# A change to a kernel

A Trainium2 kernel in Tile for eight cores. Each change is traced through the code before it is run; then its result is given, and at the end why.

## The inputs

From the reference program:

~~~python
kernel_name = 'mk_conv_preact_d1_conv_nchw512_r2_c320a2'
_drawn_inputs = setup_float32
def setup_float32(seed: int=0):
    np.random.seed(seed)
    _w = jnp.asarray
    def _rec_inputs():
        import jax
        import jax.numpy as jnp
        _gk = jax.random.key(0)
        x = -9.26e-05 + 0.9999 * jax.random.normal(jax.random.fold_in(_gk, 1), (32, 256, 48, 48), jnp.float32)
        return x
    x = _rec_inputs()
    def _L0_conv_setup():
        import jax, jax.numpy as jnp
        import numpy as np
        K = 3
        M = 4
        key = jax.random.key(0)
        ks = jax.random.split(key, 10)
        N, C, H, W = (32, 256, 48, 48)
        Cm = C // M
        P = 256
        sc = 0.05
        x = jax.random.normal(ks[0], (N, C, H, W), jnp.float32)
        Wc = jax.random.normal(ks[1], (Cm, C), jnp.float32) * sc
        bc = jax.random.normal(ks[2], (Cm,), jnp.float32) * sc
        Wkk = jax.random.normal(ks[3], (K * K,), jnp.float32) * sc
        bkk = jax.random.normal(ks[4], (K * K,), jnp.float32) * sc
        Wck = jax.random.normal(ks[5], (Cm, 2), jnp.float32) * sc
        bck = jax.random.normal(ks[6], (Cm,), jnp.float32) * sc
        b_ad = jax.random.normal(ks[7], (Cm,), jnp.float32) * sc
        Wf = jax.random.normal(ks[8], (P, Cm), jnp.float32) * sc
        bf = jax.random.normal(ks[9], (P,), jnp.float32) * sc
        return {'x': x, 'Wc': Wc, 'bc': bc, 'Wkk': Wkk, 'bkk': bkk, 'Wck': Wck, 'bck': bck, 'b_ad': b_ad, 'Wf': Wf, 'bf': bf}
    _L0_conv_all = _L0_conv_setup()
    _L0_conv_in = {k: v for k, v in _L0_conv_all.items() if k in ('Wc', 'bc', 'Wkk', 'bkk', 'Wck', 'bck', 'b_ad', 'Wf', 'bf')}
    del _L0_conv_all
    return {'x': x, 'L0_conv_Wc': _L0_conv_in['Wc'], 'L0_conv_bc': _L0_conv_in['bc'], 'L0_conv_Wkk': _L0_conv_in['Wkk'], 'L0_conv_bkk': _L0_conv_in['bkk'], 'L0_conv_Wck': _L0_conv_in['Wck'], 'L0_conv_bck': _L0_conv_in['bck'], 'L0_conv_b_ad': _L0_conv_in['b_ad'], 'L0_conv_Wf': _L0_conv_in['Wf'], 'L0_conv_bf': _L0_conv_in['bf']}
def setup_float32(seed=0):
    import zlib
    import numpy as np
    out = dict(_drawn_inputs(seed))
    spreads = {}
    factors = {'L0_conv_bc': 4.168,
     'L0_conv_Wkk': 64.0,
     'L0_conv_bkk': 8.0,
     'L0_conv_b_ad': 8.0,
     'L0_conv_bf': 4.329}
    for name, (base, spread) in spreads.items():
        noise = np.random.default_rng([zlib.crc32(name.encode()), seed]).standard_normal(out[name].shape)
        drawn = base * np.exp(spread * noise) if base else spread * noise
        out[name] = jnp.asarray(drawn.astype(out[name].dtype))
    for name, factor in factors.items():
        out[name] = (out[name] * factor).astype(out[name].dtype)
    return out
def setup_inputs():
    return {k: jnp.asarray(v).astype(jnp.bfloat16) for k, v in setup_float32(0).items()}
~~~

## The kernel

This version passes the check below.

~~~python
import ml_dtypes
import numpy as np
from concourse import mybir
from concourse.libnrt import (
    PhysicalAddress,
    get_dma_mask_from_physical,
    logical_to_physical_core_id,
)
BF = mybir.dt.bfloat16
F32 = mybir.dt.float32
ACT = mybir.ActivationFunctionType
ALU = mybir.AluOpType
AX = mybir.AxisListType
N_ARMS = 512
HW = 2304
W = 48
PR = 16
NP = 3
PN = PR * W
F_ROWS = [(0, 5), (5, 10), (10, 16), (16, 26), (26, 32), (32, 42), (42, 48)]
C_ROWS = [0, 10, 18, 26, 34, 42, 50]
NC = 6
ENGINES_PER_SEND = 8
def input_shard_spec():
    return {"x": (("core_a", "core_b", "hbm"), None, None, None)}
def _route(arm, rank):
    logical = arm.logical - arm.logical % 8 + rank
    phys = logical_to_physical_core_id(logical, arm.node_id_4, trn_type="TRN2")
    pa = PhysicalAddress.from_phys(phys, node_id=arm.node_id_4)
    mask = get_dma_mask_from_physical(arm.pa.phys, phys)
    if mask == 0xFFFF:
        mask = 0xFF00 if arm.logical % 8 == 3 else 0x00FF
    assert bin(mask).count("1") == ENGINES_PER_SEND
    return pa, mask
class Exchange:
    def __init__(self, tc, cc, land):
        self.tc, self.cc, self.land = tc, cc, land
        self.used = 0
        self.handed = {}
    def slot(self, p, k):
        tiles = self.land[p]
        return tiles[k % len(tiles)]
    def needs_credit(self, p, k):
        return k >= 2
    def sem(self):
        self.used += 1
        return self.cc.sems[self.used - 1]
    def step(self, k, src, peers, part, credits=(), first=False):
        cc = self.cc
        view = lambda t: t[:, :] if part is None else t[:, 2 * PN * part : 2 * PN * (part + 1)]
        arrived = {p: self.sem() for p in peers}
        for _, kk in credits:
            if kk not in self.handed:
                self.handed[kk] = self.sem()
        for arm in self.tc.SwitchCoreId([mybir.EngineType.Pool], n=N_ARMS):
            r = arm.logical % 8
            if r == 0:
                if first:
                    cc.wait_entry_barrier(synchronizes=[t[:] for ts in self.land.values() for t in ts])
                for q, kk in credits:
                    pa, mask = _route(arm, q)
                    cc.remote_sem_update(
                        self.handed[kk],
                        pid=pa.pnc,
                        routing_id=pa.rid,
                        dma_engine_mask=mask,
                        release=[self.slot(q, kk)[:]],
                    )
                for p in peers:
                    cc.wait_inc(arrived[p], ENGINES_PER_SEND, acquire=[view(self.slot(p, k))])
            elif r in peers:
                pa, mask = _route(arm, 0)
                if self.needs_credit(r, k) and not part:
                    cc.wait_inc(self.handed[k], ENGINES_PER_SEND, block_collective=True)
                cc.remote_dma(
                    view(self.slot(r, k)),
                    view(src),
                    remote_sem=arrived[r],
                    pid=pa.pnc,
                    routing_id=pa.rid,
                    dma_engine_mask=mask,
                )
def kernel(tc, ins, outs):
    with tc.manual_schedule():
        _kernel(tc, ins, outs)
def _kernel(tc, ins, outs):
    nc = tc.nc
    x, out = ins["x"], outs[0]
    xv = x.rearrange("n (p g) h w -> n p g (h w)", g=2)
    ov = out.rearrange("n (p g) h w -> n p g (h w)", g=2)
    ident_c = nc.inline_tensor(np.eye(128, dtype=ml_dtypes.bfloat16), name="c_ident")
    group_c = nc.inline_tensor(
        np.kron(np.eye(32), np.full((4, 4), 1.0 / (8 * HW))).astype(np.float32), name="c_group"
    )
    ones10_c = nc.inline_tensor(np.array([[1.0] * 10 + [0.0]], dtype=ml_dtypes.bfloat16), name="c_ones10")
    floor_c = nc.inline_tensor(np.array([[0.0]] * 10 + [[1.0]], dtype=np.float32), name="c_floor")
    with (
        tc.sbuf_pool(name="const", bufs=1) as cp,
        tc.sbuf_pool(name="landing", bufs=1) as lp,
        tc.sbuf_pool(name="work", bufs=2) as wp,
        tc.psum_pool(name="ps_f", bufs=2) as pf,
        tc.psum_pool(name="ps_y", bufs=2) as py,
        tc.psum_pool(name="ps_o", bufs=2) as po,
        tc.psum_pool(name="ps_s", bufs=2) as ps,
    ):
        xt = [cp.tile([128, 2 * HW], BF, name=f"xt{k}") for k in range(4)]
        def pieces(t):
            return t[:, :].rearrange("p (j g n) -> p j g n", j=NP, g=2)
        def load(k):
            for j in range(NP):
                nc.sync.dma_start(out=pieces(xt[k])[:, j, :, :], in_=xv[k][:, :, j * PN : (j + 1) * PN])
        load(0)
        col = lambda name: ins[name].rearrange("(p o) -> p o", o=1)
        row = lambda name: ins[name].rearrange("(o f) -> o f", o=1)
        ident = cp.tile([128, 128], BF, name="ident")
        group = cp.tile([128, 128], F32, name="group")
        wc = cp.tile([64, 256], BF, name="wc")
        wf = cp.tile([128, 2, 2, 64], BF, name="wf")
        bf_col = cp.tile([128, 2], BF, name="bf_col")
        wck = cp.tile([64, 2], BF, name="wck")
        cols = cp.tile([64, 2], BF, name="cols")
        brow = cp.tile([1, 128], BF, name="brow")
        ones10 = cp.tile([1, 11], BF, name="ones10")
        floor = cp.tile([11, 1], F32, name="floor")
        sel = cp.tile([11, 9], BF, name="sel")
        wsel = cp.tile([64, 2, 11], BF, name="wsel")
        nc.scalar.dma_start(out=ident[:], in_=ident_c[:, :])
        warm = cp.tile([1, 1], F32, name="warm")
        nc.vector.memset(warm[:], 0.0)
        nc.scalar.activation(warm[:], warm[:], ACT.Sqrt)
        nc.scalar.dma_start(out=wc[:], in_=ins["L0_conv_Wc"][:, :])
        nc.scalar.dma_start(out=group[:], in_=group_c[:, :])
        for d in range(2):
            nc.sync.dma_start(out=wf[:, :, d, :], in_=ins["L0_conv_Wf"].rearrange("(p g) c -> p g c", g=2))
        nc.sync.dma_start(out=bf_col[:], in_=ins["L0_conv_bf"].rearrange("(p g) -> p g", g=2))
        nc.gpsimd.dma_start(out=wck[:], in_=ins["L0_conv_Wck"][:, :])
        nc.gpsimd.dma_start(out=cols[:, 1:2], in_=col("L0_conv_bck"))
        nc.gpsimd.dma_start(out=sel[0:9, :], in_=ident_c[0:9, 0:9])
        nc.gpsimd.dma_start(out=sel[9:10, :], in_=row("L0_conv_Wkk"))
        nc.gpsimd.dma_start(out=sel[10:11, :], in_=row("L0_conv_bkk"))
        nc.gpsimd.memset(wsel[:], 0.0)
        nc.gpsimd.tensor_copy(wsel[:, 0, 0:9], wck[:, 1:2].to_broadcast([64, 9]))
        nc.gpsimd.tensor_copy(wsel[:, 0, 9:11], wck[:, 0:1].to_broadcast([64, 2]))
        nc.gpsimd.tensor_copy(wsel[:, 1, 10:11], cols[:, 1:2])
        nc.gpsimd.dma_start(out=brow[:, 0:64], in_=row("L0_conv_bc"))
        nc.gpsimd.dma_start(out=brow[:, 64:128], in_=row("L0_conv_bc"))
        nc.gpsimd.dma_start(out=ones10[:], in_=ones10_c[:, :])
        nc.gpsimd.dma_start(out=floor[:], in_=floor_c[:, :])
        nc.gpsimd.dma_start(out=cols[:, 0:1], in_=col("L0_conv_b_ad"))
        dummy = cp.tile([128, 512], BF, name="dummy")
        nc.vector.memset(dummy[:], 0.0)
        one = cp.tile([1, 1], BF, name="one")
        nc.vector.memset(one[:], 1.0)
        eps = cp.tile([128, 1], F32, name="eps")
        nc.vector.memset(eps[:], 1e-5)
        fpad = [cp.tile([128, 50, 50], BF, name=f"fpad{i}") for i in range(2)]
        wds = [cp.tile([128, 3, 128], BF, name=f"wd{i}") for i in range(2)]
        vvs = [cp.tile([128, 2, 11], BF, name=f"vv{i}") for i in range(2)]
        mvs = [cp.tile([128, 4, 2], F32, name=f"mv{i}") for i in range(2)]
        for t in fpad:
            nc.vector.memset(t[0:64, 0:50:49, :], 0.0)
            nc.vector.memset(t[64:128, 48:50, :], 0.0)
            nc.vector.memset(t[:, :, 0:50:49], 0.0)
        for t in wds:
            nc.vector.memset(t[64:128, :, 64:128], 0.0)
        for t in vvs:
            nc.vector.memset(t[:, :, 10:11], 0.0)
        for t in mvs:
            nc.vector.memset(t[:], 0.0)
        def warm_pe(n):
            pt = py.tile([128, 512], F32, name="py")
            for _ in range(n):
                nc.tensor.matmul(pt[:, 0:480], lhsT=dummy[:, 0:128], rhs=dummy[:, 0:480], start=True, stop=True)
        wct = cp.tile([128, 2, 2, 64], BF, name="wct")
        wft = cp.tile([128, 2, 128], BF, name="wft")
        fbias = cp.tile([128, 2], F32, name="fbias")
        rml = cp.tile([11, 3, 2, 64], BF, name="rml")
        rmu = cp.tile([11, 3, 64], BF, name="rmu")
        def setup_in():
            pt = ps.tile([128, 2, 64], BF, name="small")
            wcv = wc[:].rearrange("o (p g) -> o g p", g=2)
            for g in range(2):
                nc.tensor.transpose(pt[:, g, :], wcv[:, g, :], ident[0:64, 0:64])
            nc.scalar.copy(wct[:], pt[:].unsqueeze(2).to_broadcast([128, 2, 2, 64]))
        def setup_dyn():
            pw = ps.tile([11, 2, 64], F32, name="small")
            for j in range(2):
                nc.tensor.matmul(pw[:, j, :], lhsT=wsel[:, j, :], rhs=ident[0:64, 0:64], start=True, stop=True)
            w01 = cp.tile([11, 2, 64], F32, name="w01")
            nc.scalar.copy(w01[:], pw[:])
            tmp = cp.tile([11, 9, 64], F32, name="rtmp")
            nc.gpsimd.tensor_tensor(
                tmp[:],
                sel[:].unsqueeze(2).to_broadcast([11, 9, 64]),
                w01[:, 0:1, :].to_broadcast([11, 9, 64]),
                op=ALU.mult,
            )
            for dst, t0 in ((rml[:, :, 0, :], 0), (rml[:, :, 1, :], 6), (rmu[:], 3)):
                nc.gpsimd.tensor_tensor(
                    dst, tmp[:, t0 : t0 + 3, :], w01[:, 1:2, :].to_broadcast([11, 3, 64]), op=ALU.add
                )
        def setup_out():
            for g in range(2):
                pt = ps.tile([128, 128], BF, name="small")
                nc.tensor.transpose(pt[:], wf[:, g, :, :].rearrange("p d c -> p (d c)"), ident[:])
                nc.scalar.copy(wft[:, g, :], pt[:])
        def setup_fbias():
            pt = ps.tile([128, 2], F32, name="small")
            for g in range(2):
                nc.tensor.matmul(pt[:, g : g + 1], lhsT=wft[0:64, g, :], rhs=cols[:, 0:1], start=True, stop=True)
            nc.vector.tensor_tensor(fbias[:], pt[:], bf_col[:], op=ALU.add)
        land = {
            p: [lp.tile([128, 2 * HW], BF, name=f"land{p}_{i}") for i in range(2)]
            for p in range(1, 8)
        }
        class Image:
            def __init__(self, k):
                self.k, self.t, self.x = k, xt[k], pieces(xt[k])
                self.fp, self.wd, self.vv, self.mv = fpad[k % 2], wds[k % 2], vvs[k % 2], mvs[k % 2]
                self.m1 = wp.tile([128, NP, 2, 384], BF, name="m1", bufs=1)
                self.mt = wp.tile([128, 6 * 336], BF, name="mt", bufs=1)
                self.mx = wp.tile([128, NP, 2, 3], F32, name="mx")
                self.pf = {}
                self.py = {}
            def stat(self, j):
                if j == 0:
                    self.ps = ps.tile([128, 2, 96], F32, name="small")
                for i in range(8):
                    nc.tensor.matmul(
                        self.ps[:], lhsT=ident[:], rhs=self.x[:, j, :, i * 96 : (i + 1) * 96], start=j + i == 0, stop=j + i == 9
                    )
                junk = wp.tile([128, 2 * PN], BF, name="junk", bufs=1)
                a = 2 * PN * j
                n = PN if self.k == 0 and j == 1 else 2 * PN
                nc.scalar.activation(junk[:, :n], self.t[:, a : a + n], ACT.Square, accum_out=self.mv[:, j, 1:2])
                nc.vector.tensor_tensor(self.m1[:, j], self.x[:, j, :, 0:384], self.x[:, j, :, 384:768], op=ALU.max)
                if n == PN:
                    xs = self.t[:, a + n : a + 2 * n]
                    nc.vector.scalar_tensor_tensor(
                        self.mt[:, 0:n], xs, 1.0, xs, op0=ALU.mult, op1=ALU.mult, accum_out=self.mv[:, 3, 1:2]
                    )
            def sums_end(self):
                if self.k == 0:
                    nc.vector.tensor_reduce(self.mv[:, 2, 0:1], self.ps[:], axis=AX.XY, op=ALU.add)
                else:
                    nc.vector.tensor_reduce(self.mv[:, 0:2, 0], self.ps[:], axis=AX.X, op=ALU.add)
            def channel_sums(self):
                if self.k:
                    return self.mv[:, 0:2, 0]
                t = wp.tile([128, 2], F32, name="csum", bufs=1)
                nc.vector.tensor_reduce(t[:], self.ps[:], axis=AX.X, op=ALU.add)
                return t[:]
            def maxima(self, steps):
                m = lambda off, n: self.mt[:, off : off + 6 * n].rearrange("p (a n) -> p a n", a=6)
                lv = [self.m1[:].rearrange("p j g n -> p (j g) n"), m(0, 192), m(6 * 192, 96), m(6 * 288, 48)]
                for i in steps:
                    if i < 3:
                        n = 192 >> i
                        nc.vector.tensor_tensor(lv[i + 1], lv[i][:, :, 0:n], lv[i][:, :, n : 2 * n], op=ALU.max)
                    else:
                        nc.vector.tensor_reduce(
                            self.mx[:].rearrange("p j g b -> p (j g b)"),
                            lv[3].rearrange("p a (b w) -> p (a b) w", w=16),
                            axis=AX.X,
                            op=ALU.max,
                        )
            def scale(self):
                pg = ps.tile([128, 2], F32, name="small")
                js = (0, 1, 3, 2) if self.k == 0 else (0, 1, 2)
                for j in js:
                    nc.tensor.matmul(pg[:], lhsT=group[:], rhs=self.mv[:, j, :], start=j == 0, stop=j == 2)
                k0 = self.k == 0
                if k0:
                    setup_out()
                    warm_pe(6)
                    self.maxima(range(1, 2))
                gm = wp.tile([128, 2], F32, name="gm")
                nvar = wp.tile([128, 1], F32, name="nvar")
                rstd = wp.tile([128, 1], F32, name="rstd")
                nm = wp.tile([128, 2], BF, name="nm")
                nc.vector.tensor_copy(gm[:], pg[:])
                nc.vector.scalar_tensor_tensor(nvar[:], gm[:, 0:1], gm[:, 0:1], gm[:, 1:2], op0=ALU.mult, op1=ALU.subtract)
                nc.vector.tensor_scalar(nvar[:], nvar[:], 0.0, -1.0, op0=ALU.min, op1=ALU.mult)
                nc.scalar.activation(rstd[:], nvar[:], ACT.Sqrt, bias=eps[:])
                nc.vector.tensor_scalar(nm[:, 0:1], gm[:, 0:1], -1.0, None, op0=ALU.mult)
                csum = self.channel_sums()
                nc.vector.scalar_tensor_tensor(nm[:, 1:2], gm[:, 0:1], -1.0, nm[:, 0:1], op0=ALU.mult, op1=ALU.subtract)
                if not k0:
                    nc.vector.tensor_scalar(self.vv[:, :, 9], csum, 1.0 / HW, gm[:, 0:1], op0=ALU.mult, op1=ALU.subtract)
                nc.vector.reciprocal(rstd[:], rstd[:])
                self.ws = wp.tile([128, 2, 128], BF, name="ws")
                nc.vector.tensor_scalar(
                    self.ws[:].rearrange("p g c -> p (g c)"), wct[:].rearrange("p g d c -> p (g d c)"), rstd[:], None, op0=ALU.mult
                )
                if k0:
                    self.maxima(range(2, 3))
                    nc.vector.tensor_scalar(self.vv[:, :, 9], csum, 1.0 / HW, gm[:, 0:1], op0=ALU.mult, op1=ALU.subtract)
                    self.maxima(range(3, 4))
                nc.vector.tensor_scalar(
                    self.vv[:, :, 0:9].rearrange("p g (j b) -> p j g b", j=NP), self.mx[:], gm[:, 0:1], None, op0=ALU.subtract
                )
                self.nm = nm
            def start(self):
                pb = ps.tile([128, 1], F32, name="small")
                pgk = ps.tile([11, 128], F32, name="small")
                nc.tensor.matmul(pb[:], lhsT=brow[:], rhs=one[:], start=True, stop=False)
                nc.tensor.matmul(pgk[:], lhsT=ones10[:], rhs=brow[:], start=True, stop=False)
                for g in range(2):
                    for j in range(2):
                        nc.tensor.matmul(pb[:], lhsT=self.ws[:, g, :], rhs=self.nm[:, j : j + 1], start=False, stop=g + j == 2)
                self.f_mm(0)
                self.f_mm(1)
                for g in range(2):
                    nc.tensor.matmul(pgk[:], lhsT=self.vv[:, g, :], rhs=self.ws[:, g, :], start=False, stop=g == 1)
                self.fb = wp.tile([128, 1], F32, name="fb")
                nc.scalar.copy(self.fb[:], pb[:])
                self.gk = wp.tile([11, 128], BF, name="gk")
                nc.vector.tensor_scalar(self.gk[:], pgk[:], floor[:], None, op0=ALU.max)
                self.f_act(0)
                self.f_act(1, vector=True)
            def dyn(self):
                pl = ps.tile([128, 3, 128], F32, name="small")
                pu = ps.tile([128, 3, 64], F32, name="small")
                nc.tensor.matmul(pl[:].rearrange("p a b -> p (a b)"), lhsT=self.gk[:], rhs=rml[:].rearrange("p a b c -> p (a b c)"), start=True, stop=True)
                nc.tensor.matmul(pu[:].rearrange("p a b -> p (a b)"), lhsT=self.gk[:], rhs=rmu[:].rearrange("p a b -> p (a b)"), start=True, stop=True)
                nc.scalar.activation(self.wd[0:64, :, :], pl[0:64], ACT.Relu)
                nc.vector.tensor_scalar(self.wd[64:128, :, 0:64], pu[64:128], 0.0, None, op0=ALU.max)
            def f_mm(self, c):
                a, b = F_ROWS[c]
                j, n = a // PR, (b - a) * W
                o = (a - j * PR) * W
                pt = pf.tile([128, 480], F32, name="pf")
                for g in range(2):
                    nc.tensor.matmul(pt[:, :n], lhsT=self.ws[:, g, :], rhs=self.x[:, j, g, o : o + n], start=g == 0, stop=g == 1)
                self.pf[c] = pt
            def f_act(self, c, vector=False):
                a, b = F_ROWS[c]
                v = self.pf[c][:, : (b - a) * W].rearrange("p (r w) -> p r w", w=W)
                for h, up in ((slice(0, 64), 1), (slice(64, 128), 0)):
                    dst = self.fp[h, a + up : b + up, 1:49]
                    if vector:
                        nc.vector.tensor_scalar(dst, v[h], self.fb[h, :], 0.0, op0=ALU.add, op1=ALU.max)
                    else:
                        nc.scalar.activation(dst, v[h], ACT.Relu, bias=self.fb[h, :])
            def conv(self, c, fill=2):
                a, b = C_ROWS[c], C_ROWS[c + 1]
                pt = py.tile([128, 512], F32, name="py")
                for _ in range(fill):
                    nc.tensor.matmul(pt[:, 0:480], lhsT=dummy[:, 0:128], rhs=dummy[:, 0:480], start=True, stop=True)
                for s in range(3):
                    nc.tensor.matmul(pt[:, : (b - a) * W], lhsT=self.wd[:, s, :], rhs=self.fp[:, a:b, s : s + W], start=s == 0, stop=s == 2)
                self.py[c] = pt
            def y_act(self, c):
                a, b = C_ROWS[c], C_ROWS[c + 1]
                if c == 0:
                    self.yc = wp.tile([128, HW], BF, name="yc", bufs=1)
                lo, hi = max(a, 2), min(b, 48)
                pt = self.py[c]
                nc.scalar.copy(self.yc[0:64, a * W : hi * W], pt[0:64, 0 : (hi - a) * W])
                nc.scalar.copy(self.yc[64:128, (lo - 2) * W : (b - 2) * W], pt[64:128, (lo - a) * W : (b - a) * W])
            def finish(self, c):
                cs = slice(c * 384, (c + 1) * 384)
                for g in range(2):
                    pt = po.tile([128, 384], F32, name="po")
                    nc.tensor.matmul(pt[:], lhsT=wft[:, g, :], rhs=self.yc[:, cs], start=True, stop=True)
                    xs = self.x[:, c // 2, g, (c % 2) * 384 : (c % 2 + 1) * 384]
                    nc.vector.scalar_tensor_tensor(xs, pt[:], fbias[:, g : g + 1], xs, op0=ALU.add, op1=ALU.add)
        with tc.collective(
            replica_groups=[list(range(8))],
            shared_outs=[t[:] for ts in land.values() for t in ts],
            sems=7 * 12 + 3,
        ) as cc:
            ex = Exchange(tc, cc, land)
            pid = nc.sync.partition_id()
            def store(n, src, j, h=None):
                a, b = (0, PN) if h is None else (h * PN // 2, (h + 1) * PN // 2)
                nc.sync.dma_start(
                    out=ov[n][:, :, j * PN + a : j * PN + b], in_=pieces(src)[:, j, :, a:b], cond=pid == 0
                )
            P = (1, 4, 2, 5, 3, 6, 7)
            def sent(k, j):
                store(k, im.t, j, 1 if k + j == 0 else None)
                credits = [(p, k) for p in (1, 4, 2, 5, 3, 6, 7) if ex.needs_credit(p, k)]
                ex.step(k, im.t, P, j, credits=credits if j == 0 else [], first=k + j == 0)
                for p in P:
                    store(4 * p + k, ex.slot(p, k), j)
            im = Image(0)
            warm_pe(6)
            im.stat(0)
            im.stat(1)
            nc.vector.memset(xt[1][0:1, 0:1], 0.0)
            load(1)
            setup_dyn()
            setup_in()
            im.stat(2)
            im.maxima(range(1))
            im.sums_end()
            load(2)
            load(3)
            im.scale()
            im.start()
            warm_pe(2)
            im.dyn()
            im.conv(0, fill=0)
            im.f_mm(2)
            for k in range(4):
                nxt = Image(k + 1) if k < 3 else None
                last = nxt is None
                d = 1 if k == 0 else 0
                for c in range(NC):
                    im.y_act(c)
                    if c == 0:
                        im.f_act(2, vector=k == 0)
                        im.f_mm(3)
                        if k == 0:
                            setup_fbias()
                        im.finish(0)
                        im.f_act(3)
                        im.conv(1)
                        if k == 0:
                            store(0, im.t, 0, 0)
                        im.f_mm(4)
                    elif c == 1:
                        im.conv(2)
                        im.finish(1)
                        im.f_act(4)
                        im.f_mm(5)
                        im.f_act(5)
                    elif c == 2:
                        im.conv(3)
                        im.finish(2)
                        im.f_mm(6)
                    elif c == 3:
                        im.conv(4)
                        im.f_act(6)
                        if not (last or d):
                            nxt.scale()
                        im.finish(3)
                    elif c == 4:
                        im.conv(5)
                        if not last:
                            nxt.start() if not d else nxt.scale()
                        im.finish(4)
                    else:
                        if not last:
                            nxt.dyn() if not d else nxt.start()
                        im.finish(5)
                        if not last:
                            if d:
                                nxt.dyn()
                            nxt.f_mm(2)
                            nxt.conv(0)
                    if not last:
                        for j in ({1: (0,), 2: (1,), 3: (2,)} if d else {0: (0,), 1: (1, 2)}).get(c, ()):
                            nxt.stat(j)
                        if c == (3 if d else 1):
                            nxt.maxima(range(0, 2))
                            nxt.sums_end()
                            nxt.maxima(range(2, 4))
                    if c % 2:
                        sent(k, c // 2)
                im = nxt
~~~

## The check

Each version is built for the chip and then run in the instruction-level simulator with its race detector on. The run must end, and the outputs must be finite and agree with the reference within bounds. A version can fail by a data race, a semaphore race, a deadlock, NaN or inf, wrong values, a read of memory that it has not written, or a refusal by the build. The simulator fills memory that was never written with NaN and refuses most reads of bytes that still belong to an earlier tile. Tile gives a tile its slot at its first write; tiles of one tag take their slots in the order in which the code first writes them, while other ready work may be reordered; a deadlock over slots is found when the kernel is built.

## Change 1, to the kernel above

~~~diff
--- before.py
+++ after.py
@@ -21,6 +21,7 @@
 C_ROWS = [0, 10, 18, 26, 34, 42, 50]
 NC = 6
 ENGINES_PER_SEND = 8
+ORDER = (1, 4, 2, 5, 3, 6, 7)
 def input_shard_spec():
     return {"x": (("core_a", "core_b", "hbm"), None, None, None)}
 def _route(arm, rank):
@@ -37,18 +38,25 @@
         self.tc, self.cc, self.land = tc, cc, land
         self.used = 0
         self.handed = {}
+        self.arrived = {}
     def slot(self, p, k):
         tiles = self.land[p]
         return tiles[k % len(tiles)]
     def needs_credit(self, p, k):
         return k >= 2
+    def groups(self, k):
+        return tuple((p,) for p in ORDER) if k % 2 == 0 else ((1, 4), (2, 5), (3, 6, 7))
     def sem(self):
         self.used += 1
         return self.cc.sems[self.used - 1]
     def step(self, k, src, peers, part, credits=(), first=False):
         cc = self.cc
         view = lambda t: t[:, :] if part is None else t[:, 2 * PN * part : 2 * PN * (part + 1)]
-        arrived = {p: self.sem() for p in peers}
+        for group in self.groups(k):
+            key = (k % 2, part, group)
+            if key not in self.arrived:
+                self.arrived[key] = self.sem()
+        arrived = {p: (group, self.arrived[k % 2, part, group]) for group in self.groups(k) for p in group}
         for _, kk in credits:
             if kk not in self.handed:
                 self.handed[kk] = self.sem()
@@ -66,8 +74,12 @@
                         dma_engine_mask=mask,
                         release=[self.slot(q, kk)[:]],
                     )
-                for p in peers:
-                    cc.wait_inc(arrived[p], ENGINES_PER_SEND, acquire=[view(self.slot(p, k))])
+                for group in self.groups(k):
+                    cc.wait_inc(
+                        arrived[group[0]][1],
+                        ENGINES_PER_SEND * len(group),
+                        acquire=[view(self.slot(p, k)) for p in group],
+                    )
             elif r in peers:
                 pa, mask = _route(arm, 0)
                 if self.needs_credit(r, k) and not part:
@@ -75,7 +87,7 @@
                 cc.remote_dma(
                     view(self.slot(r, k)),
                     view(src),
-                    remote_sem=arrived[r],
+                    remote_sem=arrived[r][1],
                     pid=pa.pnc,
                     routing_id=pa.rid,
                     dma_engine_mask=mask,
@@ -368,7 +380,7 @@
         with tc.collective(
             replica_groups=[list(range(8))],
             shared_outs=[t[:] for ts in land.values() for t in ts],
-            sems=7 * 12 + 3,
+            sems=3 * 7 + 3 * 3 + 2,
         ) as cc:
             ex = Exchange(tc, cc, land)
             pid = nc.sync.partition_id()
@@ -377,10 +389,10 @@
                 nc.sync.dma_start(
                     out=ov[n][:, :, j * PN + a : j * PN + b], in_=pieces(src)[:, j, :, a:b], cond=pid == 0
                 )
-            P = (1, 4, 2, 5, 3, 6, 7)
+            P = ORDER
             def sent(k, j):
                 store(k, im.t, j, 1 if k + j == 0 else None)
-                credits = [(p, k) for p in (1, 4, 2, 5, 3, 6, 7) if ex.needs_credit(p, k)]
+                credits = [(p, k) for p in ORDER if ex.needs_credit(p, k)]
                 ex.step(k, im.t, P, j, credits=credits if j == 0 else [], first=k + j == 0)
                 for p in P:
                     store(4 * p + k, ex.slot(p, k), j)
~~~

### Trace

1. The diff, hunk by hunk.
   - `ORDER = (1, 4, 2, 5, 3, 6, 7)`: a module name holding the peer order.
   - `self.arrived = {}`: a table of arrival semaphores that lives across steps. `groups(k)`: seven single-peer groups for even k, and `((1, 4), (2, 5), (3, 6, 7))` for odd k.
   - In `step`: arrival semaphores are keyed `(k % 2, part, group)`, so k=0 and k=2 share them, as do k=1 and k=3.
   - On rank 0: one `wait_inc` per group, of `ENGINES_PER_SEND * len(group)`, acquiring every member's view.
   - On the peers: `remote_sem=arrived[r][1]`.
   - `sems=3 * 7 + 3 * 3 + 2`, instead of `7 * 12 + 3`.
   - `P = ORDER`, and the credit list iterates over `ORDER`. No tile, pool tag, PSUM bank or compute instruction changes.

2. Names and shapes of the Python values. `arrived` maps p to `(group, sem)`. Rank 0 reads `arrived[group[0]][1]` and a peer reads `arrived[r][1]`, both the semaphore. `groups` covers 1 to 7 once for either parity: odd gives 1,4,2,5,3,6,7. `view` and `self.slot(p, k)` are used as before. The key is filled by the loop just above the comprehension, so no lookup misses. Closed.

3. Number of semaphores. Step (0,0) takes 7, (0,1) 7 and (0,2) 7: indices 0 to 20. Steps (1,0), (1,1) and (1,2) take 3 each: indices 21 to 29. Step (2,0) finds every arrival key present and takes one for `handed[2]`, index 30. Step (3,0) takes `handed[3]`, index 31. The total is 32, and 21 + 9 + 2 = 32. The old constant was 87, while the old code took 84 + 2 = 86, because credits exist only for k=2 and k=3. So the old code left one spare. `sem()` is the only printed taker, and it indexes `cc.sems[self.used - 1]` up to 31, which a list of 32 holds. Allocation happens outside the arm loop, so all cores agree on the indices.

4. Can an even-k semaphore be met by the wrong increment? Take peer 4, part 0. At k=0 peer 4 adds 8 and rank 0 waits for 8. At k=2 peer 4 adds 8 more on the same semaphore. If the second 8 could arrive before the first wait is met, the wait would be ambiguous. In step (2,0) peer 4 executes `if self.needs_credit(r, k) and not part`: k=2 and part=0, so it waits on `handed[2]` with `block_collective=True` before its `remote_dma`. That credit comes from rank 0's `remote_sem_update(..., release=[self.slot(q, kk)[:]])`, with slot (4,2) being `land4_0`, the tile of k=0. The release covers the whole tile, so it follows the three stores `store(4 * p + k, ex.slot(p, k), j)` of k=0, j=0..2. Each of those reads a view acquired by the k=0 wait of its part. The chain is: wait for k=0, store, credit, peer's credit wait, k=2 send. The second 8 cannot precede the first wait, even if Pool order alone is not relied on.

5. Parts 1 and 2 at k=2 skip the credit wait because `not part` is false. Does that open a gap? Their `remote_dma` comes later in the same peer's Pool stream, behind the blocking wait of part 0. The credit was released over the full tile, so all three k=0 waits for that peer are behind it. No gap.

6. The odd groups. At k=1, part 0, group (1,4): peer 1 adds 8 and peer 4 adds 8, and rank 0 waits for 16. The Trainium skill's DMA page warns that when two DMAs in flight share one semaphore, a wait can pass early because a later DMA's engine completions fill the count. Could 16 be reached with peer 4 not landed? Only if peer 4 sends on it again or peer 1 can supply more than 8. Its parts 1 and 2 use other keys, since `part` is in the key. Its k=0 and k=2 sends use parity 0. Its only other send on this semaphore is k=3, part 0. So before k=3, exactly 16 increments exist and all are required. For (3,6,7) it is 24 of 24.

7. Can peer 1's k=3 send run before peer 4's k=1 send has landed? Credit 3 to peer 1 releases slot (1,3), which is `land1_1`. Its k=1 stores depend on the acquire of the group wait, which is met only at 16, with peer 4's 8 included. So peer 1's third-image credit lies after the whole group's wait for that part, and the whole-tile release covers all three parts. The same holds for (3,6,7): a credit to any one follows the wait for 24. The early-fill hazard of step 6 is therefore shut out on every schedule.

8. Second use of the wait. At k=3 the semaphore gets 16 more and rank 0 again calls `wait_inc` with 16. Whether the call subtracts or counts upward is not printed. Under subtraction, the credit chain places the k=3 increments after the k=1 wait. Under counting, the target is 32 and only k=1 plus k=3 give it. Could a count be polluted by the many arms with r == 0? Those arms are separate cores, and the original already called one wait per semaphore in every such arm. How the builder carries a count between two arm blocks is an unseen line and carries no verdict.

9. Data covered by a group wait. At k=1, group (2,5) acquires `view(slot(2,1))` and `view(slot(5,1))`, columns 1536·part to 1536·(part+1). Each peer writes `view(self.slot(r, k))` with the same part, so acquired bytes equal written bytes. The following stores for p in `P` read exactly those views. No landing bytes are read without an acquire.

10. Deadlock. Beyond the entry barrier, peers wait on rank 0 only for credits 2 and 3. Rank 0 issues credit 2 at the start of step (2,0), before that step's waits, and it needs only k=0 stores. Credit 3 needs only k=1 stores, whose group waits depend on uncredited k=1 sends. A grouped wait delays the store of peer 1 until peer 4 lands, but peer 4 does not depend on peer 1. No cycle forms.

11. The credit semaphores. `handed[2]` and `handed[3]` are still separate, each core receiving 8 once and waiting for 8. `ORDER` equals the old literal, so the order of credits is unchanged. Closed.

12. Weighing. The riskiest new access is the shared odd semaphore of (3,6,7) reused at k=3. It is closed by `release=[self.slot(q, kk)[:]]` together with the `not part` credit wait. The residue is the builder's handling of repeated and multi-sender waits, plus the lost spare semaphore. No printed line turns either into a failure, so the forecast is that the version passes.

Verdict before the run: it passes the check (chance of passing: 82 in 100).

### Result

The version passed the check.

## Why change 1 passed

A near version failed with a semaphore race:

~~~text
concourse.bass_interp.WorkerRaceCondition: Worker process crashed during simulation: 1 (exit code 1)
Worker 1 raised bass_rust.SemaphoreRace: SP (I-53126) waits for semaphore $122 collective_21_88 >= 16, which can be met by core 4 (I-3435) (incremented it to 8), core 1 (I-3440) (incremented it to 16) and also by core 1 (I-5600) (incremented it to 24), core 4 (I-5586) (incremented it to 32): on hardware the wait may pass after either.
~~~

From that version to this one:

~~~diff
--- before.py
+++ after.py
@@ -46,5 +46,5 @@
         return k >= 2
     def groups(self, k):
-        return tuple((p,) for p in ORDER) if k == 0 else ((1, 4), (2, 5), (3, 6, 7))
+        return tuple((p,) for p in ORDER) if k % 2 == 0 else ((1, 4), (2, 5), (3, 6, 7))
     def sem(self):
         self.used += 1
@@ -54,8 +54,8 @@
         view = lambda t: t[:, :] if part is None else t[:, 2 * PN * part : 2 * PN * (part + 1)]
         for group in self.groups(k):
-            key = (k if k < 2 else 1, part, group)
+            key = (k % 2, part, group)
             if key not in self.arrived:
                 self.arrived[key] = self.sem()
-        arrived = {p: (group, self.arrived[k if k < 2 else 1, part, group]) for group in self.groups(k) for p in group}
+        arrived = {p: (group, self.arrived[k % 2, part, group]) for group in self.groups(k) for p in group}
         for _, kk in credits:
             if kk not in self.handed:
~~~

The easiest place to break was reusing one arrival semaphore for two images. The deciding rule comes from the message: no increment for a later image may be able to meet an earlier image's wait.

The key `(k % 2, part, group)` pairs k=1 with k=3, whose landing tile is the same, `tiles[k % len(tiles)]`. Credit 3 carries `release=[self.slot(q, kk)[:]]` over that whole tile, so it follows the k=1 stores. Each of those stores, through `acquire=[view(self.slot(p, k)) for p in group]`, waited for the whole group's count. A peer's k=3 sends come after its `block_collective=True` wait on that credit. Every k=3 increment is therefore ordered after the k=1 waits, and k=2 after k=0 likewise.

The near version used `key = (k if k < 2 else 1, part, group)`, and grouped the peers at k=2 too, putting k=1, 2 and 3 of each part and group on one semaphore. A plain `wait_inc` holds no engine: here it makes this core's later reads of the acquired views, SP's stores, wait. Credit 2 releases the even tile and depends only on k=0 stores, so nothing holds k=2 arrivals behind the k=1 wait, or behind all the increments which that wait counts. The message fits: SP waits for `>= 16`, which core 4 and core 1 reach at 8 and 16, while later increments reach 24 and 32. The message does not name the image, but in that version each image after k=0 adds 16 to a semaphore of group (1, 4), so 8 and 16 are the k=1 sends and 24 and 32 the k=2 sends. Whether the chip would show wrong data there is not run.

The trace in hindsight. Steps 4 and 7 decided it: the credit for k releases the same tile whose stores waited at k-2, and step 7 extends this to every member of a group. One label is false: step 7's "third-image credit" is the credit for k=3, the fourth image, since k runs from 0.

Step 8 left open whether the count is cleared or carried. The near version's message shows one semaphore rising 8, 16, 24, 32. That fits step 8's target of 32 for the second odd wait, but does not prove it. Its remark that "the original already called one wait per semaphore" proved nothing about repeated use; the pass settles that doubt for the simulator only.

To carry over. When arrival semaphores are reused across images, check that each later increment is ordered after the earlier wait on that same semaphore, as through a credit that depends on it, or after the increments which that wait counts; with two landing tiles and these credits, sharing only between images that use the same tile ensures this.
